# Attention phase reworked: output accumulator alternates between two PSUM banks, vacuum and row-sum work issued earlier, and the W row-sum broadcast moved into the first feed-forward chunk

A Trainium2 kernel in raw Bass, reviewed for correctness before it was run.

## The reference

~~~python
import numpy as np
import jax
import jax.numpy as jnp
def _softmax(x, axis=-1):
    return jax.nn.softmax(x, axis=axis)
def _gelu(x):
    return jax.nn.gelu(x, approximate=True)
def _silu(x):
    return jax.nn.silu(x)
def _sigmoid(x):
    return jax.nn.sigmoid(x)
def _layernorm(x, axis=-1, eps=1e-05):
    m = jnp.mean(x, axis=axis, keepdims=True)
    v = jnp.var(x, axis=axis, keepdims=True)
    return (x - m) / jnp.sqrt(v + eps)
def _scatter_add(tgt, idx, src, axis=0):
    return tgt.at[idx].add(src)
def _segment_sum(src, seg, n):
    return jax.ops.segment_sum(src, seg, n)
kernel_name = 'mk_macaron_d1_jaxref_r8_34c978'
def setup_inputs(seed: int=0):
    np.random.seed(seed)
    _w = jnp.asarray
    def _L0_attn_setup():
        import jax, jax.numpy as jnp
        import numpy as np
        D_MODEL = 128
        THRESH = 0.01
        key = jax.random.key(seed)
        kx, kw = jax.random.split(key)
        x = jax.random.normal(kx, (4, 256, D_MODEL), dtype=jnp.float32)
        W = jax.random.normal(kw, (D_MODEL, D_MODEL), dtype=jnp.float32) / np.sqrt(D_MODEL)
        return {'x': x, 'W': W}
    _L0_attn_in = _L0_attn_setup()
    def _L0_ffn_setup():
        import jax, jax.numpy as jnp
        import numpy as np
        B, S, D, H, E, K = (4, 256, 128, 512, 4, 2)
        key = jax.random.key(seed)
        ks = jax.random.split(key, 7)
        s1 = 1.0 / np.sqrt(D)
        s2 = 1.0 / np.sqrt(H)
        return {'x': jax.random.normal(ks[0], (B, S, D), jnp.float32), 'w1': jax.random.uniform(ks[1], (E, D, H), jnp.float32, -s1, s1), 'b1': jax.random.uniform(ks[2], (E, H), jnp.float32, -s1, s1), 'w2': jax.random.uniform(ks[3], (E, H, D), jnp.float32, -s2, s2), 'b2': jax.random.uniform(ks[4], (E, D), jnp.float32, -s2, s2), 'wr': jax.random.uniform(ks[5], (D, E), jnp.float32, -s1, s1), 'br': jax.random.uniform(ks[6], (E,), jnp.float32, -s1, s1)}
    _L0_ffn_in = _L0_ffn_setup()
    _d = {'L0_attn_x': _L0_attn_in['x'], 'L0_attn_W': _L0_attn_in['W'], 'L0_ffn_w1': _L0_ffn_in['w1'], 'L0_ffn_b1': _L0_ffn_in['b1'], 'L0_ffn_w2': _L0_ffn_in['w2'], 'L0_ffn_b2': _L0_ffn_in['b2'], 'L0_ffn_wr': _L0_ffn_in['wr'], 'L0_ffn_br': _L0_ffn_in['br']}
    _x0 = _d['L0_attn_x']
    _d['L0_attn_x'] = jax.random.normal(jax.random.fold_in(jax.random.key(seed), 1), (2, 1024, 128), dtype=_x0.dtype)
    del _x0
    return _d
def reference(L0_attn_x, L0_attn_W, L0_ffn_w1, L0_ffn_b1, L0_ffn_w2, L0_ffn_b2, L0_ffn_wr, L0_ffn_br):
    def _L0_attn_ref(x, W):
        import jax, jax.numpy as jnp
        import numpy as np
        D_MODEL = 128
        THRESH = 0.01
        B, T, D = x.shape
        scale = 1.0 / jnp.sqrt(jnp.asarray(D, x.dtype))
        scores = jnp.einsum('btd,bsd->bts', x, x) * scale
        probs = jax.nn.softmax(scores, axis=-1)
        vacuum_mask = probs < THRESH
        vacuum_energy = jnp.where(vacuum_mask, probs, 0.0)
        vac_sum = vacuum_energy.sum(axis=-1, keepdims=True)
        vac_in = jnp.broadcast_to(vac_sum, (B, T, D))
        casimir = jnp.einsum('btd,od->bto', vac_in, W)
        sparse_probs = jnp.where(vacuum_mask, 0.0, probs)
        sparse_probs = sparse_probs / (sparse_probs.sum(axis=-1, keepdims=True) + 1e-09)
        attended = jnp.einsum('bts,bsd->btd', sparse_probs, x)
        return attended + casimir * 0.01
    def _L0_ffn_ref(x, w1, b1, w2, b2, wr, br):
        import jax, jax.numpy as jnp
        import numpy as np
        B, S, D, H, E, K = (4, 256, 128, 512, 4, 2)
        Bx, Sx, Dx = x.shape
        xf = x.reshape(-1, Dx)
        logits = xf @ wr + br
        topk_vals, topk_idx = jax.lax.top_k(logits, K)
        gates = jax.nn.softmax(topk_vals, axis=-1)
        h = jax.nn.gelu(jnp.einsum('nd,edh->enh', xf, w1) + b1[:, None, :], approximate=False)
        y = jnp.einsum('enh,ehd->end', h, w2) + b2[:, None, :]
        c = jnp.einsum('eh,ehd->ed', jax.nn.gelu(b1, approximate=False), w2) + b2
        c_sum = c.sum(axis=0)
        yt = jnp.transpose(y, (1, 0, 2))
        y_sel = jnp.take_along_axis(yt, topk_idx[:, :, None], axis=1)
        c_sel = c[topk_idx]
        out = jnp.einsum('nk,nkd->nd', gates, y_sel - c_sel + c_sum[None, None, :])
        return out.reshape(Bx, Sx, Dx)
    x = L0_attn_x
    x = x + 0.5 * _L0_ffn_ref(_layernorm(x, axis=-1), L0_ffn_w1, L0_ffn_b1, L0_ffn_w2, L0_ffn_b2, L0_ffn_wr, L0_ffn_br)
    x = x + _L0_attn_ref(_layernorm(x, axis=-1), L0_attn_W)
    x = x + 0.5 * _L0_ffn_ref(_layernorm(x, axis=-1), L0_ffn_w1, L0_ffn_b1, L0_ffn_w2, L0_ffn_b2, L0_ffn_wr, L0_ffn_br)
    return x
_drawn_inputs = setup_inputs
def setup_inputs(seed=0):
    import zlib
    import numpy as np
    out = dict(_drawn_inputs(seed))
    spreads = {}
    factors = {'L0_attn_W': 200.0, 'L0_ffn_br': 2.893}
    for name, (base, spread) in spreads.items():
        noise = np.random.default_rng([zlib.crc32(name.encode()), seed]).standard_normal(out[name].shape)
        drawn = base * np.exp(spread * noise) if base else spread * noise
        out[name] = jnp.asarray(drawn.astype(out[name].dtype))
    for name, factor in factors.items():
        out[name] = (out[name] * factor).astype(out[name].dtype)
    return out
~~~

## The kernel before

This version passed the check below.

Parts that the change does not touch are left out, as marked.

~~~python
from contextlib import ExitStack
import concourse.bass as bass
from concourse import mybir
F32 = mybir.dt.float32
F32R = mybir.dt.float32r
ALU = mybir.AluOpType
ACT = mybir.ActivationFunctionType
AX = mybir.AxisListType
P = 128
TOP_K = 2
THRESH = 0.01
LN_EPS = 1e-5
SUM_EPS = 1e-9
LAG = 3
NBUF = 4
CT = 4
def wait(engine, semaphore, count):
    if not isinstance(count, int) or count > 0:
        engine.wait_ge(semaphore, count)
def build(nc, x, W, w1, b1, w2, b2, wr, br, out):
    B, T, D = x.shape
    E, _, H = w1.shape
    assert D == P and T % (CT * P) == 0 and H % P == 0
    N = B * T
    CH = CT * P
    NCH = N // CH
    NT = N // P
    TB = T // P
    QB = T // CH
    HT = H // P
    K = E * HT
    TILES = NCH * K
    SCALE = float(D) ** -0.5
    assert K % NBUF == 0 and K == 16 and E == 4 and QB == 2 and NCH == 4
    GATE_STEP = [3, 7, 10, 12]
    BACK_STEP = 5
    XT_STEP, LOGIT_STEP, LOGIT_T_STEP = 7, 10, 12
    GATE_T_STEP = 1
    EARLY_STEP = [13, 15]
    EARLY = len(EARLY_STEP)
    NEXP = 3
    ATT_T_STEP = 14
    ROUTER_OPS = 14
    with ExitStack() as ctx:
        def sb(name, shape, dt=F32):
            return ctx.enter_context(nc.sbuf_tensor(name, shape, dt))
        def sem(name):
            return ctx.enter_context(nc.semaphore(name))
        X = sb("X", [P, NT, D])
# ... lines 50 to 111 left out
        Z = sb("Z", [P, NT])
# ... lines 113 to 116 left out
        h_ps = ctx.enter_context(nc.psum_tensor("h_ps", [P, 4, CH], F32))
        y_ps = ctx.enter_context(nc.psum_tensor("y_ps", [P, 2, CH], F32))
        prep_ps = ctx.enter_context(nc.psum_tensor("prep_ps", [P, CH], F32))
        side_ps = ctx.enter_context(nc.psum_tensor("side_ps", [P, CH], F32))
# ... lines 121 to 155 left out
        def _(sp):
# ... lines 157 to 173 left out
            for c in range(NCH):
                sp.wait_ge(resid_done, NCH + c + 1)
                sp.dma_start(chunk_view(out, c), x_tiles(c)).then_inc(out_done, 16)
            sp.wait_ge(out_done, 16 * NCH)
        @block.tensor
        def _(pe):
            mm, transpose = nc.tensor.matmul, nc.tensor.transpose
            def three_passes(ps, s_hi, s_lo, m_hi, m_lo, start=True, stop=True):
                mm(ps, s_lo, m_hi, start=start, stop=False)
                mm(ps, s_hi, m_lo, start=False, stop=False)
                return mm(ps, s_hi, m_hi, start=False, stop=stop)
            def up(ph, c, k):
                C = ph * NCH + c
# ... lines 187 to 189 left out
                if isinstance(c, int) and C == 0 and j == 0:
# ... lines 191 to 193 left out
                    else:
                        pe.wait_ge(w_lo_done, 2 * e)
                wait(pe, h_gelu, C * K + k - NBUF + 1)
                cols = slice(j * P, (j + 1) * P)
                three_passes(h_ps[:, k % NBUF, :], w1_hi[:, e, cols], w1_lo[:, e, cols],
                             chunk(xT_hi, c), chunk(xT_lo, c)).then_inc(h_up, 1)
            def down(ph, c, k):
                C = ph * NCH + c
                e, j = k // HT, k % HT
                if j == 0:
                    wait(pe, gated, C * E + e - 1)
                    if isinstance(c, int) and C == 0:
                        pe.wait_ge(w2_hi_done, e + 1)
# ... lines 207 to 217 left out
            def x_T(C):
                wait(pe, gate_rows_done, C)
                normed_T(ffn_norm, C, prep_ps, xT_ps)
            def router_logits(c, C):
                pe.wait_ge(xT_lo_done, C + 1)
                if isinstance(C, int) and C == 0:
                    pe.wait_ge(wr_done, 1)
                mm(prep_ps[:], wr_pad[:], chunk(xT_lo, c), start=True, stop=False)
                mm(prep_ps[:], wr_pad[:], chunk(xT_hi, c), start=False, stop=True).then_inc(logit_ps, 1)
            def logits_T(C):
                for t in range(CT):
                    last = transpose(prep_ps[:, t * 2 * E:(t + 1) * 2 * E],
                                     logit_rows[:, t * P:(t + 1) * P], ident[0:2 * E, 0:2 * E])
                last.then_inc(logitT_ps, 1)
            def gates_T(C):
                pe.wait_ge(router, ROUTER_OPS * (C + 1))
                for t in range(CT):
                    last = transpose(prep_ps[0:2 * E, t * P:(t + 1) * P], gate_parts[:, t, :], ident[:])
                last.then_inc(gateT_ps, 1)
            def gate_broadcast(C, e, att_waits):
                if e == 0:
                    pe.wait_ge(gate_rows_done, C + 1)
                    if att_waits is not None:
                        wait(pe, aT_lo_done, att_waits)
                elif e == 1:
                    wait(pe, resid_done, C)
                wait(pe, gate_all_done, C * E + e)
                mm(side_ps[:], gate_sel[:, e, :], gate_rows[:], start=True, stop=True).then_inc(gate_all_ps, 1)
            def back(C, last_of_phase=False):
                pe.wait_ge(y_sum_done, (E - 1) * (C + 1))
                pe.wait_ge(gate_all_done, E * (C + 1) + (0 if last_of_phase else 1))
                for t in range(CT):
                    last = transpose(side_ps[:, t * P:(t + 1) * P], y_sum[:, t * P:(t + 1) * P], ident[:])
                last.then_inc(back_ps, 1)
            def scores(s, half):
                b = s // TB
                c = b * QB + half
                if half == 0:
                    if s < EARLY:
                        pe.wait_ge(h_gelu, (NCH - 1) * K + K - NBUF + 2 * s + 2)
                    wait(pe, exp_done, s - 1)
                    if s % TB == 0:
                        pe.wait_ge(aT_lo_done, (b + 1) * QB)
                tile = slice(s * P, (s + 1) * P)
                last = three_passes(h_ps[:, 2 * (s % 2) + half, :], aT_hi[:, tile], aT_lo[:, tile],
                                    chunk(aT_hi, c), chunk(aT_lo, c))
                if half == QB - 1:
                    last.then_inc(score_ps, 1)
            def ffn_chunk(ph, c, first=False, last=False):
                C = ph * NCH + c
                for k in range(K):
                    if k == LOGIT_T_STEP and not last:
                        pe.wait_ge(logit_rows_done, C + 2)
                    if k + LAG < K:
                        up(ph, c, k + LAG)
                    elif not last:
                        up(ph, c + 1, k + LAG - K)
                    if k in GATE_STEP:
                        e = GATE_STEP.index(k)
                        gate_broadcast(C, e, (C - 1 if ph == 0 else NCH))
                    if k == BACK_STEP and not first:
                        back(C - 1)
                    if not last:
                        if k == XT_STEP:
                            x_T(C + 1)
                        if k == LOGIT_STEP:
                            router_logits(c + 1, C + 1)
                        if k == LOGIT_T_STEP:
                            logits_T(C + 1)
                    if k == ATT_T_STEP and ph == 0 and not first:
                        pe.wait_ge(gate_all_done, E * (C + 1))
                        normed_T(att_norm, C - 1, side_ps, aT_ps)
                    if ph == 0 and last and k in EARLY_STEP:
                        scores(EARLY_STEP.index(k), 0)
                        scores(EARLY_STEP.index(k), 1)
                    down(ph, c, k)
                    if k == GATE_T_STEP:
                        if ph == 1 and first:
                            pe.wait_ge(att_out, NCH)
                        gates_T(C)
            def ffn(ph):
                ffn_chunk(ph, 0, first=True)
                with pe.Fori(1, NCH - 1) as c:
                    ffn_chunk(ph, c)
                ffn_chunk(ph, NCH - 1, last=True)
            pe.wait_ge(ident_done, 1)
            pe.wait_ge(bias_in, 32)
            transpose(side_ps[:, 0:K + E], bias_rows[:], ident[0:K + E, 0:K + E]).then_inc(bias_ps, 1)
            x_T(0)
            up(0, 0, 0)
# ... lines 308 to 313 left out
            for e in range(E):
                pe.wait_ge(w2_in[e], 16)
                for j in range(HT):
                    last = mm(side_ps[0:1, e * D:(e + 1) * D], gelu_b1[:, e * HT + j:e * HT + j + 1],
                              w2_raw[:, e * HT + j, :], start=(j == 0), stop=(j == HT - 1))
            last.then_inc(c_row_ps, 1)
            up(0, 0, 2)
            pe.wait_ge(c_row_done, 1)
            for e in range(E):
                last = transpose(side_ps[:, e:e + 1], c_row[:, e * D:(e + 1) * D], ident[0:1, 0:1])
            last.then_inc(c_ps, 1)
            pe.wait_ge(c_step, 1)
            ffn(0)
            def kept_T(u):
                q, j = u // TB, u % TB
                if j == 0:
                    pe.wait_ge(kept_done, CT * (q + 1))
                if u == 0:
                    pe.wait_ge(gated, E * NCH)
                wait(pe, keptT_lo_done, u - 1)
                for t in range(CT):
                    last = transpose(y_ps[:, u % 2, t * P:(t + 1) * P],
                                     kept[:, (q * CT + t) % (2 * CT), j * P:(j + 1) * P], ident[:])
                last.then_inc(keptT_ps, 1)
            def attend(u):
                q, j = u // TB, u % TB
                tile = (q // QB) * TB + j
                if j == 0:
                    wait(pe, attT_done, q)
                    if q == 0:
                        pe.wait_ge(resid_done, NCH)
                        pe.wait_ge(aN_lo_done, QB)
                        pe.wait_ge(w_sum_all_done, 1)
                    if q == QB:
                        pe.wait_ge(aN_lo_done, NCH)
                pe.wait_ge(keptT_lo_done, u + 1)
                three_passes(side_ps[:], aN_hi[:, tile, :], aN_lo[:, tile, :],
                             keptT_hi[:, u % NBUF, :], keptT_lo[:, u % NBUF, :],
                             start=(j == 0), stop=(j == TB - 1)).then_inc(keptT_used, 1)
            def attend_back(q):
                pe.wait_ge(attT_done, q + 1)
                for t in range(CT):
                    last = transpose(prep_ps[:, t * P:(t + 1) * P], attT[:, t * P:(t + 1) * P], ident[:])
                last.then_inc(att_back, 1)
            for s in range(EARLY, NT + 7):
                u = 2 * (s - CT - 1)
                if 0 <= u < NCH * TB:
                    kept_T(u)
                if s < NT:
                    scores(s, 0)
                if 0 <= u - 2 < NCH * TB:
                    attend(u - 2)
                if 0 <= u + 1 < NCH * TB:
                    kept_T(u + 1)
                if s < NT:
                    scores(s, 1)
                if 0 <= u - 1 < NCH * TB:
                    attend(u - 1)
                if s == 3:
                    back(NCH - 1, last_of_phase=True)
                if s == 4:
                    pe.wait_ge(w_sum_done, 1)
                    pe.wait_ge(resid_done, NCH)
                    mm(side_ps[:, 0:D], w_sum[:].to_broadcast([P, P]), ident[:], start=True,
                       stop=True).then_inc(w_sum_ps, 1)
                if s == 6:
                    normed_T(att_norm, NCH - 1, prep_ps, aT_ps)
                if s >= 10 and (s - 10) % CT == 0 and (s - 10) // CT < NCH:
                    q = (s - 10) // CT
                    if q == 0:
                        pe.wait_ge(aT_lo_done, NCH)
                    if q == 2:
                        pe.wait_ge(router, ROUTER_OPS * NCH + 2)
                    attend_back(q)
                if s == 15:
                    pe.wait_ge(att_out, 2)
                    x_T(NCH)
                if s == 16:
                    router_logits(0, NCH)
                if s == 17:
                    pe.wait_ge(logit_rows_done, NCH + 1)
                    logits_T(NCH)
            pe.wait_ge(exp_done, NT)
            pe.wait_ge(keptT_lo_done, NCH * TB)
            pe.wait_ge(attT_done, NCH)
            for k in range(LAG):
                up(1, 0, k)
            ffn(1)
            back(2 * NCH - 1, last_of_phase=True)
        @block.scalar
        def _(act):
            def copy(dst, src):
                return nc.scalar.activation(dst, src, ACT.Copy)
            def gelu(C, k):
                act.wait_ge(h_up, C * K + k + 1)
                wait(act, h_lo_done, C * K + k - NBUF + 1)
                nc.scalar.activation(h_full[:, k % NBUF, :], h_ps[:, k % NBUF, :], ACT.Gelu, bias=b1_col[:, k:k + 1])
                wait(act, h_used, C * K + k - NBUF + 1)
                nc.scalar.activation(h_hi[:, k % NBUF, :], h_ps[:, k % NBUF, :], ACT.Gelu,
                                     bias=b1_col[:, k:k + 1]).then_inc(h_gelu, 1)
            def x_hi(c, C):
                act.wait_ge(xT_ps, C + 1)
                copy(chunk(xT_hi, c), prep_ps[:]).then_inc(xT_hi_done, 1)
            def a_hi(c, ps):
                act.wait_ge(aT_ps, c + 1)
                copy(chunk(aT_hi, c), ps[:]).then_inc(aT_hi_done, 1)
            def logit_copy(C):
                act.wait_ge(logit_ps, C + 1)
                copy(logit_rows[:], prep_ps[0:2 * E, :]).then_inc(logit_rows_done, 1)
            def tanh(C):
                act.wait_ge(router, ROUTER_OPS * C + 11)
                nc.scalar.activation(tanh_out[:], tanh_in[:], ACT.Tanh).then_inc(tanh_done, 1)
            def gate_row_copy(C):
                act.wait_ge(gateT_ps, C + 1)
                wait(act, gate_all_ps, E * C)
                copy(gate_rows[:], prep_ps[0:2 * E, :]).then_inc(gate_rows_done, 1)
            def gate_copy(C, e):
                act.wait_ge(gate_all_ps, C * E + e + 1)
                wait(act, gated, C * E + e - 1)
                copy(gate_all[:, e % 2, :], side_ps[:]).then_inc(gate_all_done, 1)
            def w_split_hi(e, w):
                if w == 1:
                    act.wait_ge(w1_in[e], 16)
                    copy(w1_hi[:, e, :], w1_raw[:, e, :]).then_inc(w1_hi_done, 1)
                else:
                    act.wait_ge(w2_in[e], 16)
                    tiles = slice(e * HT, (e + 1) * HT)
                    copy(w2_hi[:, tiles, :], w2_raw[:, tiles, :]).then_inc(w2_hi_done, 1)
            def exp(s):
                act.wait_ge(score_ps, s + 1)
                wait(act, kept_done, s - NEXP + 1)
                nc.scalar.activation(expS[:, s % NEXP, :],
                                     h_ps[:, 2 * (s % 2):2 * (s % 2) + 2, :].rearrange("p a n -> p (a n)"),
                                     ACT.Exp, scale=SCALE, accum_out=Z[:, s:s + 1]).then_inc(exp_done, 1)
            def ffn_chunk(ph, c, first=False, last=False):
                C = ph * NCH + c
# ... lines 450 to 480 left out
            act.wait_ge(bias_ps, 1)
            nc.scalar.activation(gelu_b1[:], side_ps[:, 0:K], ACT.Gelu).then_inc(gelu_b1_done, 1)
            x_hi(0, 0)
            act.wait_ge(bias_col_done, 1)
# ... lines 485 to 487 left out
            gelu(0, 1)
            w_split_hi(1, 1)
            act.wait_ge(c_row_ps, 1)
            copy(c_row[:], side_ps[0:1, :]).then_inc(c_row_done, 1)
            gelu(0, 2)
            tanh(0)
            ffn(0)
            def kept_hi(u):
                act.wait_ge(keptT_ps, u + 1)
                wait(act, keptT_used, u - NBUF + 1)
                copy(keptT_hi[:, u % NBUF, :], y_ps[:, u % 2, :]).then_inc(keptT_hi_done, 1)
            for s in range(EARLY, NT + 7):
                u = 2 * (s - CT - 1)
                if s == EARLY:
                    exp(EARLY - 1)
                if 0 <= u < NCH * TB:
                    kept_hi(u)
                if s >= 10 and (s - 10) % CT == 0 and (s - 10) // CT < NCH:
                    q = (s - 10) // CT
                    act.wait_ge(keptT_used, TB * (q + 1))
                    wait(act, att_back, q)
                    copy(attT[:], side_ps[:]).then_inc(attT_done, 1)
                if 0 <= u + 1 < NCH * TB:
                    kept_hi(u + 1)
                if s < NT:
                    exp(s)
                if s == 7:
                    a_hi(NCH - 1, prep_ps)
                if s == 15:
                    x_hi(0, NCH)
                if s == 16:
                    logit_copy(NCH)
                if s == 18:
                    tanh(NCH)
            act.wait_ge(keptT_used, NCH * TB)
            ffn_start(NCH)
            ffn(1)
        @block.gpsimd
        def _(pool):
            gp = nc.gpsimd
            def rstd(norm, C):
                pool.wait_ge(norm.var_done, C + 1)
                gp.tensor_tensor(norm.var_eps[:], norm.mean_var[:, :, 1], eps[:], ALU.add).then_inc(norm.eps_done, 1)
# ... lines 531 to 541 left out
            def add_expert(C, e):
                pool.wait_ge(gated, C * E + e + 1)
                wait(pool, y_sum_done, C * (E - 1) + e - 1)
                gp.tensor_tensor(y_sum[:], y_sum[:], y_gated[:, e % 2, :], ALU.add).then_inc(y_sum_done, 1)
            def a_natural_lo(c):
                pool.wait_ge(aN_hi_done, c + 1)
                gp.tensor_tensor(aN_lo[:, bass.ds(c * CT, CT), :], att_norm.y[:], aN_hi[:, bass.ds(c * CT, CT), :],
                                 ALU.subtract).then_inc(aN_lo_done, 1)
            def ffn_chunk(ph, c, first=False, last=False):
                C = ph * NCH + c
# ... lines 552 to 565 left out
            def ffn(ph):
# ... lines 567 to 570 left out
                add_expert(ph * NCH + NCH - 1, E - 1)
            gp.memset(ident[:], 0.0).then_inc(zeroed, 1)
            gp.memset(neg_half[:], -0.5).then_inc(zeroed, 1)
            gp.memset(eps[:], LN_EPS).then_inc(zeroed, 1)
# ... lines 575 to 591 left out
        def _(dve):
# ... lines 593 to 597 left out
            def norm_var(norm):
                for t in range(CT):
                    last = ve.bn_aggr(norm.mean_var[:, t, :], norm.stats[:, t, :])
                last.then_inc(norm.var_done, 1)
            def normalise(norm, c, C):
                dve.wait_ge(norm.rstd_done, C + 1)
                for t in range(CT):
# ... lines 605 to 607 left out
            def x_lo(c, C):
                dve.wait_ge(xT_hi_done, C + 1)
                ve.tensor_tensor(chunk(xT_lo, c), prep_ps[:], chunk(xT_hi, c), ALU.subtract).then_inc(xT_lo_done, 1)
            def a_natural_hi(c):
                dve.wait_ge(att_norm.y_done, c + 1)
                ve.tensor_copy(aN_hi[:, bass.ds(c * CT, CT), :], att_norm.y[:]).then_inc(aN_hi_done, 1)
            def a_lo(c, ps):
                dve.wait_ge(aT_hi_done, c + 1)
                ve.tensor_tensor(chunk(aT_lo, c), ps[:], chunk(aT_hi, c), ALU.subtract).then_inc(aT_lo_done, 1)
            def pairs(a, own):
                return a[:].unsqueeze(3 if own else 2).to_broadcast([P, CT, E, E])
            def router_rank(C):
# ... lines 620 to 622 left out
                ve.tensor_tensor(logits_lo[:], ps[:, :, E:2 * E], br_all[:].unsqueeze(1).to_broadcast([P, CT, E]),
                                 ALU.add).then_inc(router, 1)
                dve.wait_ge(router, n + 1)
                ve.tensor_tensor(logits[:], ps[:, :, 0:E], logits_lo[:], ALU.add).then_inc(router, 1)
                dve.wait_ge(router, n + 2)
                ve.tensor_tensor(greater[:], pairs(logits, False), pairs(logits, True), ALU.is_gt).then_inc(router, 1)
                ve.tensor_tensor(equal[:], pairs(logits, False), pairs(logits, True), ALU.is_equal).then_inc(router, 1)
                dve.wait_ge(router, n + 4)
                flat = equal[:].rearrange("p t e f -> p t (e f)")
                ve.tensor_tensor(flat, flat, before[:].rearrange("p e f -> p (e f)").unsqueeze(1)
                                 .to_broadcast([P, CT, E * E]), ALU.mult).then_inc(router, 1)
            def router_choice(C):
                n = ROUTER_OPS * C
                dve.wait_ge(router, n + 5)
                ve.tensor_tensor(greater[:], greater[:], equal[:], ALU.add).then_inc(router, 1)
                dve.wait_ge(router, n + 6)
                ve.tensor_reduce(rank[:], greater[:], AX.X, ALU.add).then_inc(router, 1)
                dve.wait_ge(router, n + 7)
                ve.tensor_scalar(taken[:], rank[:], TOP_K - 0.5, None, ALU.is_lt).then_inc(router, 1)
                ve.scalar_tensor_tensor(out=taken_logits[:], in0=rank[:], scalar=TOP_K - 0.5, in1=logits[:],
                                        op0=ALU.is_lt, op1=ALU.mult).then_inc(router, 1)
                dve.wait_ge(router, n + 9)
                ve.tensor_reduce(taken_sum[:], taken_logits[:], AX.X, ALU.add).then_inc(router, 1)
                dve.wait_ge(router, n + 10)
                ve.scalar_tensor_tensor(out=tanh_in[:], in0=taken_sum[:].unsqueeze(2).to_broadcast([P, CT, E]),
                                        scalar=-0.5, in1=logits[:], op0=ALU.mult, op1=ALU.add).then_inc(router, 1)
            def router_gates(C):
                dve.wait_ge(tanh_done, C + 1)
                n = ROUTER_OPS * C
                ve.scalar_tensor_tensor(out=gates[:], in0=tanh_out[:], scalar=1.0, in1=taken[:], op0=ALU.add,
                                        op1=ALU.mult).then_inc(router, 1)
                dve.wait_ge(router, n + 12)
                ve.tensor_copy(gate_parts[:, :, 0:E].bitcast(F32R), gates[:]).then_inc(router, 1)
                dve.wait_ge(router, n + 13)
                ve.tensor_tensor(gate_parts[:, :, E:2 * E], gates[:], gate_parts[:, :, 0:E],
                                 ALU.subtract).then_inc(router, 1)
            def lo(C, k):
                dve.wait_ge(h_gelu, C * K + k + 1)
                wait(dve, h_used, C * K + k - NBUF + 1)
                b = k % NBUF
                ve.tensor_tensor(h_lo[:, b, :], h_full[:, b, :], h_hi[:, b, :], ALU.subtract).then_inc(h_lo_done, 1)
            def gate(C, e):
                dve.wait_ge(h_used, C * K + (e + 1) * HT)
                dve.wait_ge(gate_all_done, C * E + e + 1)
                if e == 0:
                    wait(dve, back_ps, C)
                if e == E - 1:
                    dve.wait_ge(y_sum_done, C * (E - 1) + E - 3)
# ... lines 671 to 674 left out
            def residual(c, C):
                dve.wait_ge(back_ps, C + 1)
                ve.scalar_tensor_tensor(out=x_tiles(c), in0=side_ps[:].rearrange("p (t d) -> p t d", t=CT),
                                        scalar=0.25, in1=x_tiles(c), op0=ALU.mult, op1=ALU.add).then_inc(resid_done, 1)
            def threshold(s):
                dve.wait_ge(exp_done, s + 1)
                ve.tensor_scalar(Z_thresh[:, s:s + 1], Z[:, s:s + 1], THRESH, None, ALU.mult).then_inc(thresh_done, 1)
            def keep(s):
                dve.wait_ge(thresh_done, s + 1)
                q = s // CT
                wait(dve, keptT_ps, TB * (q - 1))
                ve.scalar_tensor_tensor(out=kept[:, s % (2 * CT), :], in0=expS[:, s % NEXP, :],
                                        scalar=Z_thresh[:, s:s + 1], in1=expS[:, s % NEXP, :], op0=ALU.is_ge,
                                        op1=ALU.mult, accum_out=kept_sum[:, s:s + 1]).then_inc(kept_done, 1)
            def ffn_chunk(ph, c, first=False, last=False):
                C = ph * NCH + c
                att = ph == 0 and not first
                for k in range(K):
                    if k == 0:
                        router_gates(C)
                    if k == 0 and not first:
                        gate(C - 1, E - 1)
                    if k == 0 and first and ph == 0:
                        for later in range(1, NCH):
                            dve.wait_ge(x_in[later], 16)
                    if k == 1 and not last:
                        dve.wait_ge(ffn_norm.stats_done, C + 2)
                    if k == 5 and not first:
                        residual(c - 1, C - 1)
                    if k > HT and k % HT == 1:
                        gate(C, k // HT - 1)
                    if k == 6 and att:
                        dve.wait_ge(resid_done, C)
                    if k == 7 and att:
                        dve.wait_ge(att_norm.stats_done, C)
                    if k == 8 and not last:
                        x_lo(c + 1, C + 1)
                    if k == 11 and att:
                        a_natural_hi(c - 1)
                    if k == 15 and att:
                        a_lo(c - 1, side_ps)
                    if k + LAG < K:
                        lo(C, k + LAG)
                    elif not last:
                        lo(C + 1, k + LAG - K)
                    if k == 0 and not last:
                        norm_stats(ffn_norm, c + 1)
                    if k == 1 and not last:
                        norm_var(ffn_norm)
                    if k == 3 and not last:
                        wait(dve, xT_ps, C + 1)
                        normalise(ffn_norm, c + 1, C + 1)
                    if k == 6 and att:
                        norm_stats(att_norm, c - 1)
                    if k == 7 and att:
                        norm_var(att_norm)
                    if k == 10 and att:
                        wait(dve, aT_ps, C - 1)
                        wait(dve, aN_lo_done, C - 1)
                        normalise(att_norm, c - 1, C - 1)
                    if k == 12 and not last:
                        router_rank(C + 1)
# ... lines 737 to 750 left out
            dve.wait_ge(gelu_b1_done, 1)
            ve.tensor_copy(bias_cols[:], side_ps[:, 0:K + E]).then_inc(bias_col_done, 1)
            dve.wait_ge(wr_in, 16)
            dve.wait_ge(wr_zero, 1)
# ... lines 755 to 770 left out
            dve.wait_ge(bias_col_done, 1)
            ve.tensor_tensor(c_exp[:], side_ps[:, 0:E], b2_col, ALU.add).then_inc(c_step, 1)
            dve.wait_ge(c_step, 1)
            ve.tensor_reduce(c_sum[:], c_exp[:], AX.X, ALU.add).then_inc(c_step, 1)
            ve.tensor_tensor(c_neg[:], b2_col, c_exp[:], ALU.subtract).then_inc(c_step, 1)
            dve.wait_ge(c_step, 3)
            ve.tensor_scalar(y_shift[:], c_neg[:], c_sum[:], None, ALU.add).then_inc(c_step, 1)
            dve.wait_ge(W_in, 16)
            ve.tensor_reduce(w_sum[:], W_raw[:], AX.X, ALU.add).then_inc(w_sum_done, 1)
            dve.wait_ge(c_step, 4)
            lo(0, 2)
            ffn(0)
            def kept_lo(u):
                dve.wait_ge(keptT_hi_done, u + 1)
                wait(dve, keptT_used, u - NBUF + 1)
                ve.tensor_tensor(keptT_lo[:, u % NBUF, :], y_ps[:, u % 2, :], keptT_hi[:, u % NBUF, :],
                                 ALU.subtract).then_inc(keptT_lo_done, 1)
            def attention_sums(q):
                rows = slice(q * CT, (q + 1) * CT)
                dve.wait_ge(kept_done, CT * (q + 1))
                n = 4 * q
                ve.reciprocal(inv_Z[:], Z[:, rows]).then_inc(att_small, 1)
                ve.tensor_tensor(vac[:], Z[:, rows], kept_sum[:, rows], ALU.subtract).then_inc(att_small, 1)
                ve.scalar_tensor_tensor(out=den[:], in0=Z[:, rows], scalar=SUM_EPS, in1=kept_sum[:, rows],
                                        op0=ALU.mult, op1=ALU.add).then_inc(att_small, 1)
                dve.wait_ge(att_small, n + 3)
                ve.tensor_tensor(vac[:], vac[:], inv_Z[:], ALU.mult)
                ve.reciprocal(inv_den[:], den[:]).then_inc(att_small, 1)
                dve.wait_ge(att_small, n + 4)
            def attention_out(q):
                for t in range(CT):
                    xt = X[:, q * CT + t, :]
                    last = ve.scalar_tensor_tensor(out=xt, in0=w_sum_all[:], scalar=vac[:, t:t + 1], in1=xt,
                                                   op0=ALU.mult, op1=ALU.add)
                last.then_inc(att_vac, 1)
                dve.wait_ge(att_vac, q + 1)
                dve.wait_ge(att_back, q + 1)
                for t in range(CT):
                    xt = X[:, q * CT + t, :]
                    last = ve.scalar_tensor_tensor(out=xt, in0=prep_ps[:, t * P:(t + 1) * P], scalar=inv_den[:, t:t + 1],
                                                   in1=xt, op0=ALU.mult, op1=ALU.add)
                last.then_inc(att_out, 1)
            for s in range(EARLY, NT + 7):
                u = 2 * (s - CT - 1)
                if s == EARLY:
                    threshold(0)
                    keep(0)
                    gate(NCH - 1, E - 1)
                    threshold(1)
                    keep(1)
                if s == 4:
                    residual(NCH - 1, NCH - 1)
                    dve.wait_ge(resid_done, NCH)
                    norm_stats(att_norm, NCH - 1)
                    dve.wait_ge(att_norm.stats_done, NCH)
                    norm_var(att_norm)
                if s == 6:
                    dve.wait_ge(aT_ps, NCH - 1)
                    dve.wait_ge(aN_lo_done, NCH - 1)
                    normalise(att_norm, NCH - 1, NCH - 1)
                    a_natural_hi(NCH - 1)
                    dve.wait_ge(w_sum_ps, 1)
                    ve.tensor_scalar(w_sum_all[:], side_ps[:, 0:D], 0.01, None, ALU.mult).then_inc(w_sum_all_done, 1)
                if EARLY < s <= NT:
                    threshold(s - 1)
                if 0 <= u < NCH * TB:
                    kept_lo(u)
                if EARLY < s <= NT:
                    keep(s - 1)
                if 0 <= u + 1 < NCH * TB:
                    kept_lo(u + 1)
                if s == 7:
                    a_lo(NCH - 1, prep_ps)
                if s == 11:
                    dve.wait_ge(att_out, 1)
                    norm_stats(ffn_norm, 0)
                    dve.wait_ge(ffn_norm.stats_done, NCH + 1)
                    norm_var(ffn_norm)
                if s == 13:
                    dve.wait_ge(xT_ps, NCH)
                    normalise(ffn_norm, 0, NCH)
                if s == 16:
                    x_lo(0, NCH)
                if s == 18:
                    router_rank(NCH)
                    router_choice(NCH)
                if s >= 10 and (s - 10) % CT == 0 and (s - 10) // CT < NCH:
                    q = (s - 10) // CT
                    attention_sums(q)
                    attention_out(q)
            dve.wait_ge(att_out, NCH)
            dve.wait_ge(keptT_used, NCH * TB)
            for k in range(LAG):
                lo(NCH, k)
            ffn(1)
            gate(2 * NCH - 1, E - 1)
            residual(NCH - 1, 2 * NCH - 1)
_INS = ['L0_attn_x', 'L0_attn_W', 'L0_ffn_w1', 'L0_ffn_b1', 'L0_ffn_w2', 'L0_ffn_b2', 'L0_ffn_wr', 'L0_ffn_br']
def kernel(**inputs):
    import numpy as _np
    import concourse.bacc as _bacc
    from concourse import mybir as _mybir
    from concourse.bass_utils import run_bass_kernel_spmd as _run
    nc = _bacc.Bacc("TRN2", target_bir_lowering=False, num_devices=1)
    arrays, args = {}, []
    for name in _INS:
        a = _np.ascontiguousarray(inputs[name])
        arrays[f"in_{name}"] = a
        args.append(nc.dram_tensor(f"in_{name}", a.shape, _mybir.dt.from_np(a.dtype), kind="ExternalInput").ap())
    shape = inputs['L0_attn_x'].shape
    args.append(nc.dram_tensor("out_0", shape, _mybir.dt.float32, kind="ExternalOutput").ap())
    build(nc, *args)
    r = _run(nc, [arrays], core_ids=[0])
    return r.results[0]["out_0"]
~~~

## The change

The change shortens the attention phase by letting the attended accumulator of chunk q alternate between `side_ps` and `prep_ps`. The next chunk can then start accumulating while the previous one is copied, transposed back and added to X. The broadcast of W's row sums moves to an idle slot of `side_ps` in the first feed-forward chunk. The softmax sums and the vacuum term are issued a few steps before the attended result is due.

~~~diff
--- before.py
+++ after.py
@@ -238,8 +238,10 @@
                 if e == 0:
                     pe.wait_ge(gate_rows_done, C + 1)
                     if att_waits is not None:
                         wait(pe, aT_lo_done, att_waits)
+                elif e == 1 and isinstance(C, int) and C == 0:
+                    pe.wait_ge(w_sum_all_done, 1)
                 elif e == 1:
                     wait(pe, resid_done, C)
                 wait(pe, gate_all_done, C * E + e)
                 mm(side_ps[:], gate_sel[:, e, :], gate_rows[:], start=True, stop=True).then_inc(gate_all_ps, 1)
@@ -276,8 +278,13 @@
                         e = GATE_STEP.index(k)
                         gate_broadcast(C, e, (C - 1 if ph == 0 else NCH))
                     if k == BACK_STEP and not first:
                         back(C - 1)
+                    if k == BACK_STEP and first and ph == 0:
+                        pe.wait_ge(w_sum_done, 1)
+                        pe.wait_ge(gate_all_done, 1)
+                        mm(side_ps[:, 0:D], w_sum[:].to_broadcast([P, P]), ident[:], start=True,
+                           stop=True).then_inc(w_sum_ps, 1)
                     if not last:
                         if k == XT_STEP:
                             x_T(C + 1)
                         if k == LOGIT_STEP:
@@ -334,27 +341,32 @@
                 for t in range(CT):
                     last = transpose(y_ps[:, u % 2, t * P:(t + 1) * P],
                                      kept[:, (q * CT + t) % (2 * CT), j * P:(j + 1) * P], ident[:])
                 last.then_inc(keptT_ps, 1)
+            def att_ps(q):
+                return (side_ps, prep_ps)[q % 2]
             def attend(u):
                 q, j = u // TB, u % TB
                 tile = (q // QB) * TB + j
                 if j == 0:
-                    wait(pe, attT_done, q)
+                    wait(pe, att_out, q - 1)
                     if q == 0:
                         pe.wait_ge(resid_done, NCH)
                         pe.wait_ge(aN_lo_done, QB)
-                        pe.wait_ge(w_sum_all_done, 1)
+                    if q == 1:
+                        pe.wait_ge(aT_lo_done, NCH)
                     if q == QB:
                         pe.wait_ge(aN_lo_done, NCH)
+                    if q == NCH - 1:
+                        pe.wait_ge(router, ROUTER_OPS * NCH + 2)
                 pe.wait_ge(keptT_lo_done, u + 1)
-                three_passes(side_ps[:], aN_hi[:, tile, :], aN_lo[:, tile, :],
+                three_passes(att_ps(q)[:], aN_hi[:, tile, :], aN_lo[:, tile, :],
                              keptT_hi[:, u % NBUF, :], keptT_lo[:, u % NBUF, :],
                              start=(j == 0), stop=(j == TB - 1)).then_inc(keptT_used, 1)
             def attend_back(q):
                 pe.wait_ge(attT_done, q + 1)
                 for t in range(CT):
-                    last = transpose(prep_ps[:, t * P:(t + 1) * P], attT[:, t * P:(t + 1) * P], ident[:])
+                    last = transpose(att_ps(q)[:, t * P:(t + 1) * P], attT[:, t * P:(t + 1) * P], ident[:])
                 last.then_inc(att_back, 1)
             for s in range(EARLY, NT + 7):
                 u = 2 * (s - CT - 1)
                 if 0 <= u < NCH * TB:
@@ -370,21 +382,12 @@
                 if 0 <= u - 1 < NCH * TB:
                     attend(u - 1)
                 if s == 3:
                     back(NCH - 1, last_of_phase=True)
-                if s == 4:
-                    pe.wait_ge(w_sum_done, 1)
-                    pe.wait_ge(resid_done, NCH)
-                    mm(side_ps[:, 0:D], w_sum[:].to_broadcast([P, P]), ident[:], start=True,
-                       stop=True).then_inc(w_sum_ps, 1)
                 if s == 6:
                     normed_T(att_norm, NCH - 1, prep_ps, aT_ps)
                 if s >= 10 and (s - 10) % CT == 0 and (s - 10) // CT < NCH:
                     q = (s - 10) // CT
-                    if q == 0:
-                        pe.wait_ge(aT_lo_done, NCH)
-                    if q == 2:
-                        pe.wait_ge(router, ROUTER_OPS * NCH + 2)
                     attend_back(q)
                 if s == 15:
                     pe.wait_ge(att_out, 2)
                     x_T(NCH)
@@ -499,21 +502,21 @@
             for s in range(EARLY, NT + 7):
                 u = 2 * (s - CT - 1)
                 if s == EARLY:
                     exp(EARLY - 1)
+                if s == 7:
+                    a_hi(NCH - 1, prep_ps)
                 if 0 <= u < NCH * TB:
                     kept_hi(u)
                 if s >= 10 and (s - 10) % CT == 0 and (s - 10) // CT < NCH:
                     q = (s - 10) // CT
                     act.wait_ge(keptT_used, TB * (q + 1))
                     wait(act, att_back, q)
-                    copy(attT[:], side_ps[:]).then_inc(attT_done, 1)
+                    copy(attT[:], (side_ps, prep_ps)[q % 2][:]).then_inc(attT_done, 1)
                 if 0 <= u + 1 < NCH * TB:
                     kept_hi(u + 1)
                 if s < NT:
                     exp(s)
-                if s == 7:
-                    a_hi(NCH - 1, prep_ps)
                 if s == 15:
                     x_hi(0, NCH)
                 if s == 16:
                     logit_copy(NCH)
@@ -706,8 +709,11 @@
                     if k == 6 and att:
                         dve.wait_ge(resid_done, C)
                     if k == 7 and att:
                         dve.wait_ge(att_norm.stats_done, C)
+                    if k == 6 and first and ph == 0:
+                        dve.wait_ge(w_sum_ps, 1)
+                        ve.tensor_scalar(w_sum_all[:], side_ps[:, 0:D], 0.01, None, ALU.mult).then_inc(w_sum_all_done, 1)
                     if k == 8 and not last:
                         x_lo(c + 1, C + 1)
                     if k == 11 and att:
                         a_natural_hi(c - 1)
@@ -796,19 +802,20 @@
                 dve.wait_ge(att_small, n + 3)
                 ve.tensor_tensor(vac[:], vac[:], inv_Z[:], ALU.mult)
                 ve.reciprocal(inv_den[:], den[:]).then_inc(att_small, 1)
                 dve.wait_ge(att_small, n + 4)
-            def attention_out(q):
+            def attention_vacuum(q):
                 for t in range(CT):
                     xt = X[:, q * CT + t, :]
                     last = ve.scalar_tensor_tensor(out=xt, in0=w_sum_all[:], scalar=vac[:, t:t + 1], in1=xt,
                                                    op0=ALU.mult, op1=ALU.add)
                 last.then_inc(att_vac, 1)
+            def attention_out(q):
                 dve.wait_ge(att_vac, q + 1)
                 dve.wait_ge(att_back, q + 1)
                 for t in range(CT):
                     xt = X[:, q * CT + t, :]
-                    last = ve.scalar_tensor_tensor(out=xt, in0=prep_ps[:, t * P:(t + 1) * P], scalar=inv_den[:, t:t + 1],
+                    last = ve.scalar_tensor_tensor(out=xt, in0=(side_ps, prep_ps)[q % 2][:, t * P:(t + 1) * P], scalar=inv_den[:, t:t + 1],
                                                    in1=xt, op0=ALU.mult, op1=ALU.add)
                 last.then_inc(att_out, 1)
             for s in range(EARLY, NT + 7):
                 u = 2 * (s - CT - 1)
@@ -817,31 +824,29 @@
                     keep(0)
                     gate(NCH - 1, E - 1)
                     threshold(1)
                     keep(1)
+                if s == 7:
+                    a_lo(NCH - 1, prep_ps)
+                if s == 6:
+                    dve.wait_ge(aT_ps, NCH - 1)
+                    dve.wait_ge(aN_lo_done, NCH - 1)
+                    normalise(att_norm, NCH - 1, NCH - 1)
+                    a_natural_hi(NCH - 1)
+                if EARLY < s <= NT:
+                    threshold(s - 1)
+                if 0 <= u < NCH * TB:
+                    kept_lo(u)
+                if EARLY < s <= NT:
+                    keep(s - 1)
                 if s == 4:
                     residual(NCH - 1, NCH - 1)
                     dve.wait_ge(resid_done, NCH)
                     norm_stats(att_norm, NCH - 1)
                     dve.wait_ge(att_norm.stats_done, NCH)
                     norm_var(att_norm)
-                if s == 6:
-                    dve.wait_ge(aT_ps, NCH - 1)
-                    dve.wait_ge(aN_lo_done, NCH - 1)
-                    normalise(att_norm, NCH - 1, NCH - 1)
-                    a_natural_hi(NCH - 1)
-                    dve.wait_ge(w_sum_ps, 1)
-                    ve.tensor_scalar(w_sum_all[:], side_ps[:, 0:D], 0.01, None, ALU.mult).then_inc(w_sum_all_done, 1)
-                if EARLY < s <= NT:
-                    threshold(s - 1)
-                if 0 <= u < NCH * TB:
-                    kept_lo(u)
-                if EARLY < s <= NT:
-                    keep(s - 1)
                 if 0 <= u + 1 < NCH * TB:
                     kept_lo(u + 1)
-                if s == 7:
-                    a_lo(NCH - 1, prep_ps)
                 if s == 11:
                     dve.wait_ge(att_out, 1)
                     norm_stats(ffn_norm, 0)
                     dve.wait_ge(ffn_norm.stats_done, NCH + 1)
@@ -854,11 +859,13 @@
                 if s == 18:
                     router_rank(NCH)
                     router_choice(NCH)
                 if s >= 10 and (s - 10) % CT == 0 and (s - 10) // CT < NCH:
-                    q = (s - 10) // CT
-                    attention_sums(q)
-                    attention_out(q)
+                    attention_out((s - 10) // CT)
+                if s >= 7 and (s - 7) % CT == 0 and (s - 7) // CT < NCH:
+                    attention_sums((s - 7) // CT)
+                if s >= 8 and (s - 8) % CT == 0 and (s - 8) // CT < NCH:
+                    attention_vacuum((s - 8) // CT)
             dve.wait_ge(att_out, NCH)
             dve.wait_ge(keptT_used, NCH * TB)
             for k in range(LAG):
                 lo(NCH, k)
~~~

## The check

The check is the build for the chip, then a run in the instruction-level simulator with its race detector on. The run must end, and the outputs must be finite and agree with the reference within bounds. The ways it can end:

A. it passes
B. a data race: two accesses to the same memory (SBUF, PSUM or DRAM) that nothing orders, a PSUM bank conflict among them
C. a semaphore race: a wait that different increments can meet, or an increment or clear that is not ordered with a wait and can change what the wait sees
D. deadlock or hang: instructions wait on each other for ever, whether the build finds the cycle, the simulator stops, or the run times out
E. NaN or inf turns up in an output or on the way
F. wrong values: finite, but they differ from the reference by more than the check allows
G. a read of memory that was never written or still holds another tile's data, or an access out of bounds
H. the build refuses the kernel: no space, an operand or instruction that the hardware rules do not allow, or a check of the builder such as low-precision accumulation
I. the chip stops the program with an error

## The review, before the run

Sizes: NCH=4, TB=8, NT=16, CT=4, EARLY=2, so s runs 2 to 22 with `u = 2 * (s - CT - 1)`. Group q is accumulated at s = 6+4q to 9+4q and transposed back at s = 10+4q.

**Least trusted: `prep_ps` handed from the phase-1 router to group 3.** At s=15 to 18 `prep_ps` carries `x_T(NCH)`, `router_logits(0, NCH)` and `logits_T(NCH)`. Its last readers are the first two operations of `router_rank(NCH)` on the Vector engine. The protection used to stand before `attend_back(2)`, at the end of PE step 18. It is now inside `attend` at j == 0: `if q == NCH - 1: pe.wait_ge(router, ROUTER_OPS * NCH + 2)`.

Step 18 has u=26. The streams are:
- PE: `kept_T(26)`; `attend(24)` (q=3, j=0), which waits router >= 58; then `kept_T(27)`; `attend(25)`.
- ACT: `kept_hi(26)`; the attT copy for q=2; `kept_hi(27)`, which waits keptT_ps >= 28.
- DVE: `kept_lo(26)`; `kept_lo(27)`, which waits keptT_hi_done >= 28; then `if s == 18: router_rank(NCH)`.

Router count: rank gives 5, choice 6 and gates 3, which is 14 per chunk. Four chunks give 56. The last phase-0 chunk does not rank ahead (`if k == 12 and not last`). Increments 57 and 58 therefore come only from `router_rank(NCH)` at DVE step 18.

This closes a cycle. `attend(24)` needs router 58, which is behind `kept_lo(27)` on DVE. That needs `kept_hi(27)`, which needs `kept_T(27)`, which is behind `attend(24)` on PE. Each engine's waits block in program order, and the Trainium skill's TensorE page allows only weight loads to be pulled ahead. No other code increments keptT_ps or keptT_hi_done, so nothing breaks the cycle. In the old order the router wait came after `kept_T(27)`, so DVE could reach the rank.

**Does anything fail earlier?**
- W row sum: PE k=5 waits gate_all_done >= 1, so `gate_copy(0,0)` has read `side_ps`. `back` makes the same wait at k=5 in later chunks, so ACT's schedule supports it. DVE reads at k=6 after `w_sum_ps`. The gate broadcast e=1 at k=7 waits `w_sum_all_done`. Safe.
- In the hardware loop C is not an int, so e=1 still waits `resid_done`. Phase 1 has C=4 and does the same. Safe.
- `attend(0)` into `side_ps`: resid_done >= 4 covers the last reader. DVE now does that residual after `keep(3)` at s=4, and PE needs it at s=6. Safe.
- `attend(8)` into `prep_ps` at s=10: aT_lo_done >= 4 covers `a_hi` and `a_lo`, both at s=7. The new early position of those two needs only PE's transpose at the end of s=6. Safe.
- Bank reuse: `wait(pe, att_out, q - 1)` means `attention_out(q-2)` has finished reading. For q=2 at s=14 it needs att_out 1, produced at DVE s=10. Safe.
- `attend_back(q)` overwrites its own bank only after attT_done >= q+1. The ACT copy waits att_back >= q before rewriting attT. Safe.
- `x_T(NCH)` waits att_out >= 2, so `prep_ps` is free of group 1. Safe.
- `vac` and `inv_den`: sums at s=7+4q, vacuum at 8+4q, out at 10+4q, next sums at 11+4q, all on DVE. `att_small` is waited inside the sums and `att_vac` before out. Safe.
- `w_sum_all` is written long before its first use at s=8, and is ordered through the gate broadcast. Safe.
- kept slots, `keptT_used` counts and `exp` against `kept_done` are unchanged and consistent.
- Numerics: the formulas are the same. The vacuum term is still added before the attended term. Shapes, operands and PSUM space are unchanged.

The early steps should run cleanly with no unordered access. The kernel should then stop at s=18 with PE, ACT and DVE all waiting.

Chances: A 3%, B 2%, C 1%, D 92%, E 0.5%, F 0.5%, G 0.5%, H 0.5%, I 0%.

Forecast: D.

## The result

The version deadlocked.

~~~text
DeadlockException: Deadlock detected!
simulate(): machine quiescent with 7 timeline(s) still parked — deadlock:
  core 0 I-1113: parked on SemWait { wait: SyncWait { sync_type: semaphore, id: 155, ant_name: Some("router"), wait_mode: sem_ge_imm, wait_value: Some(58), wait_reg: None }, receive_overhead_ns: 12 }
  core 0 I-2309: parked on SemWait { wait: SyncWait { sync_type: semaphore, id: 178, ant_name: Some("keptT_ps"), wait_mode: sem_ge_imm, wait_value: Some(28), wait_reg: None }, receive_overhead_ns: 4 }
  core 0 I-2838: parked on SemWait { wait: SyncWait { sync_type: semaphore, id: 101, ant_name: Some("ffn_var_done"), wait_mode: sem_ge_imm, wait_value: Some(6), wait_reg: None }, receive_overhead_ns: 35 }
  core 0 I-2840: parked on DeviceAcquire { device: Engine { engine: Pool, component: WAIT_STAGE }, role: OTHER, parts: DeviceParts { mask: 65535, mode: 0 } }
  core 0 I-2842: parked on DeviceAcquire { device: Engine { engine: Pool, component: WAIT_STAGE }, role: OTHER, parts: DeviceParts { mask: 65535, mode: 0 } }
  core 0 I-3717: parked on SemWait { wait: SyncWait { sync_type: semaphore, id: 179, ant_name: Some("keptT_hi_done"), wait_mode: sem_ge_imm, wait_value: Some(28), wait_reg: None }, receive_overhead_ns: 11 }
  core 0 I-70: parked on SemWait { wait: SyncWait { sync_type: semaphore, id: 160, ant_name: Some("resid_done"), wait_mode: sem_ge_imm, wait_value: Some(5), wait_reg: None }, receive_overhead_ns: 0 }
  Core 0: PE waits for DVE, DVE waits for ACT, ACT waits for PE.
  The program has branches, so an instruction said to be still to come may never run.
  Core 0: PE is stuck at I-1113 (EventSemaphore, just before kernel.py:182): router (Sem155) is 56 and must be >= 58. DVE I-3720 (TensorTensor, kernel.py:626) would add 1, but comes 2 instructions after I-3717, where DVE is stuck; 41 more instructions would add to it.
  Core 0: DVE is stuck at I-3717 (EventSemaphore, just before kernel.py:792): keptT_hi_done (Sem179) is 27 and must be >= 28. ACT I-2310 (Activation, kernel.py:409) would add 1, but comes 1 instruction after I-2309, where ACT is stuck; 4 more instructions would add to it.
  Core 0: ACT is stuck at I-2309 (EventSemaphore, just before kernel.py:409): keptT_ps (Sem178) is 27 and must be >= 28. PE I-1121 (Matmult, kernel.py:342) would add 1, but comes 7 instructions after I-1113, where PE is stuck; 4 more instructions would add to it.
[cut]
~~~

## The repair

A later version passed the same check. Against the failing version:

~~~diff
--- before.py
+++ after.py
@@ -821,18 +821,20 @@
                 u = 2 * (s - CT - 1)
                 if s == EARLY:
                     threshold(0)
                     keep(0)
                     gate(NCH - 1, E - 1)
                     threshold(1)
                     keep(1)
                 if s == 7:
                     a_lo(NCH - 1, prep_ps)
+                if s == 18:
+                    router_rank(NCH)
                 if s == 6:
                     dve.wait_ge(aT_ps, NCH - 1)
                     dve.wait_ge(aN_lo_done, NCH - 1)
                     normalise(att_norm, NCH - 1, NCH - 1)
                     a_natural_hi(NCH - 1)
                 if EARLY < s <= NT:
                     threshold(s - 1)
                 if 0 <= u < NCH * TB:
                     kept_lo(u)
@@ -851,19 +853,18 @@
                     norm_stats(ffn_norm, 0)
                     dve.wait_ge(ffn_norm.stats_done, NCH + 1)
                     norm_var(ffn_norm)
                 if s == 13:
                     dve.wait_ge(xT_ps, NCH)
                     normalise(ffn_norm, 0, NCH)
                 if s == 16:
                     x_lo(0, NCH)
                 if s == 18:
-                    router_rank(NCH)
                     router_choice(NCH)
                 if s >= 10 and (s - 10) % CT == 0 and (s - 10) // CT < NCH:
                     attention_out((s - 10) // CT)
                 if s >= 7 and (s - 7) % CT == 0 and (s - 7) // CT < NCH:
                     attention_sums((s - 7) // CT)
                 if s >= 8 and (s - 8) % CT == 0 and (s - 8) // CT < NCH:
                     attention_vacuum((s - 8) // CT)
             dve.wait_ge(att_out, NCH)
             dve.wait_ge(keptT_used, NCH * TB)
~~~

## Which parts matter

Each of these was run through the same check:

- only the part of the repair at lines 830 to 830 (from `if s == 6:`) of the failing version: failed with a data race ("PsumBankConflict: PSUM bank conflict (core 0): DVE READ(prep_ps) and the earlier PE WRITE(prep_ps) both use PSUM bank 6, partitions 0-31, and nothing orders them: the earlier instruction is PE instruction #814 and engine DVE is only synchronized with PE instructions through #811. Two engines may not access one 2048-byte PSUM bank within the same 32-partition quadrant at the same time, reads included and whether or not their bytes overlap (here partitions 0-127 on PE and 0-127 on DVE): the bank is one single-ported RAM per partition and the hardware does ")
- only the part of the repair at lines 860 to 860 (from `router_rank(NCH)`) of the failing version: deadlocked, as before

## Why

The fault is where the router wait was placed. The change lets group q=3 accumulate straight into `prep_ps`, which the phase-1 router also uses. It therefore moved the guard from before `attend_back(2)` to the start of group 3, inside `attend`: `if q == NCH - 1:` followed by `pe.wait_ge(router, ROUTER_OPS * NCH + 2)`. The guard protects the right data, because the first two operations of `router_rank(NCH)` are the last readers of the transposed logits. The Vector engine, however, reaches them too late.

**Counting the semaphore.** One router round adds 5 in `router_rank`, 6 in `router_choice` and 3 in `router_gates`, which is `ROUTER_OPS = 14`. Four phase-0 rounds give 56, the value the tool reports. The wait asks for 58. Increments 57 and 58 come from `router_rank(NCH)`, which the DVE program places in step s=18, where u = 2·(18−5) = 26.

**Code order in step 18.**
- PE: `kept_T(26)`, `attend(24)` (q=3, j=0, the router wait), `kept_T(27)`, `attend(25)`.
- ACT: `kept_hi(26)`, the `attT` copy, `kept_hi(27)`, which waits keptT_ps >= 28.
- DVE: `kept_lo(26)`, `kept_lo(27)`, which waits keptT_hi_done >= 28, then `router_rank(NCH)`.

PE stops at the router wait with `kept_T(27)` still behind it, so keptT_ps stays at 27. ACT stops at `kept_hi(27)`, so keptT_hi_done stays at 27. DVE stops at `kept_lo(27)` with the rank still behind it, so router stays at 56. The tool prints exactly these values and the cycle "PE waits for DVE, DVE waits for ACT, ACT waits for PE." The version before had no cycle because PE issued `kept_T(27)` before its router wait.

The other parked entries are bystanders. SP's `resid_done` 5 and Pool's `ffn_var_done` 6 need phase-1 work from DVE, and two more entries are held at Pool's wait stage.

**The repair.** It issues `router_rank(NCH)` in step 18 before `kept_lo(26)`. On the PE side its input is `logits_T(NCH)`, at the end of step 17, so the rank no longer sits behind anything that PE holds back. PE gets 58, proceeds to `kept_T(27)`, and the chain runs on. `router_choice(NCH)` can stay where it was: it works on SBUF tensors and waits for router 61, which the rank has already supplied. This cures the cycle, since the order of the producer changes and the guard is kept.

**What the part runs show.**
- The insertion alone fails not with the deadlock but with a PSUM conflict on `prep_ps` between a DVE read and an earlier PE write. The rank then runs twice, and the second one comes after PE has been released to accumulate group 3. That is the natural reading; the message names no source line.
- The deletion alone deadlocks "as before": with no rank left in step 18, nothing raises router to 58.

So the insertion breaks the cycle, and the deletion is needed only because the call is moved rather than copied. The repair contains no unrelated lines.

Lines 620 to 622, at the head of `router_rank`, are left out, so their exact wait cannot be quoted. The passing run supports the claim that it can be met there. Moving the guard back to its old place instead was not run, and there group 3's first matmuls into `prep_ps` would not wait for the rank's reads.

## On a chip

It would hang on the chip too: three engines each wait in program order for a semaphore count that only a later instruction of another one would complete. The skill's "Debugging Trainium Hangs" names unsatisfiable semaphore waits as a cause of kernel hangs, and its TensorE page lets only weight loads be pulled ahead, so PE would not get past the wait. No chip run is shown.

## The review in hindsight

The review was right, and the forecast cycle is the one in the tool message, with the same engines, semaphores and counts (router 58, keptT_ps 28, keptT_hi_done 28). The deciding step was to list the three engines' programs for step 18 side by side and to see that "`attend(24)` needs router 58, which is behind `kept_lo(27)` on DVE". Counting the router increments to 56 and ruling out phase 0's last chunk with `if k == 12 and not last` showed that no other source could supply 57 and 58. It also compared with the old order, where the wait came after `kept_T(27)`, which explains why the earlier version ran. It did not mention that SP and Pool would be parked as well, which does not affect the finding.

## What to carry to other kernels

When a wait is moved earlier on one engine, find the instruction that raises the semaphore and list what stands before it on its own engine. If any of that depends, even through a third engine, on work now behind the moved wait, the kernel deadlocks although the guard protects the right data. Write out each engine's order for that one loop step with actual counts. When the cure is to move the producer earlier, remove its old call too: here the run with the old call left in ended in a PSUM bank conflict.
